# A change to a kernel

A Trainium2 kernel in Tile. Each change is traced through the code before it is run; then its result is given, and at the end why.

## The inputs

The reference program's inputs, by name, type and shape:

~~~text
x: float32 [32, 64, 1024]
itok_B_0_15: int32 [32]
itok_B_3_7: int32 [32]
L0_cond_weights: float32 [16, 64, 64]
L0_ffn_weight: float32 [1024, 1024]
L0_ffn_lora_A: float32 [8, 1024, 16]
L0_ffn_lora_B: float32 [8, 16, 1024]
L0_ffn_gw1: float32 [32, 1024]
L0_ffn_gb1: float32 [32]
L0_ffn_ln_gamma: float32 [32]
L0_ffn_ln_beta: float32 [32]
L0_ffn_gw2: float32 [8, 32]
L0_ffn_gb2: float32 [8]
L1_cond_weight: float32 [8, 1024, 1024]
L1_ffn_w_gate: float32 [2752, 1024]
L1_ffn_w_up: float32 [2752, 1024]
L1_ffn_w_down: float32 [1024, 2752]
~~~

## The kernel

This version passes the check below. Parts that the changes do not touch are left out, as marked.

~~~python
from contextlib import ExitStack
import numpy as np
import concourse.bass as bass
import concourse.tile as tile
from concourse import mybir
from concourse.bass import ds
from concourse._compat import with_exitstack
F32 = mybir.dt.float32
F16 = mybir.dt.float16
F8 = mybir.dt.float8e4
I32 = mybir.dt.int32
AF = mybir.ActivationFunctionType
ALU = mybir.AluOpType
AX = mybir.AxisListType
PSUM = bass.MemoryType.PSUM
DRAM = bass.MemoryType.DRAM
B, S, D = 32, 64, 1024
N = B * S
P = 128
KB = D // P
TB = 512
NTB = N // TB
NE, R = 8, 16
GH = 4 * NE
CAP = float(int(3.0 * N / NE))
NL = 8
SLOTS = 17
E0, EN = 3, 5
I = 2752
NBLK = I // P
NJ = NBLK // 2
EPS = 1e-5
XS = 64.0
WS = 1024.0
DS = 1.0 / WS
PS_ = 1.0 / (XS * WS)
TWS = 8.0
LBS = XS * WS / TWS / R
# ... lines 39 to 58 left out
):
    nc = tc.nc
    V, A, G, T, SY = nc.vector, nc.scalar, nc.gpsimd, nc.tensor, nc.sync
    const = ctx.enter_context(tc.tile_pool(name="const", bufs=1))
    big = ctx.enter_context(tc.tile_pool(name="big", bufs=8))
    stp = ctx.enter_context(tc.tile_pool(name="stp", bufs=4))
    dram = ctx.enter_context(tc.tile_pool(name="dram", bufs=1, space=DRAM))
    x1d = dram.tile([KB // 2, NTB, P, 2, TB], F32, name="x1d")
    y1d = [dram.tile([SLOTS * P + N, w], F16, name=f"y1d{i}") for i, w in enumerate((1024, 512, 512))]
    y1e = dram.tile([SLOTS * P + TB, 512], F16, name="y1e")
    qgd = [dram.tile([P, 7 * 512], F8, name=f"qgd{i}") for i in range(NBLK)]
    qdd = [dram.tile([P, NJ * P], F8, name=f"qdd{i}") for i in range(28)]
    qpd = [dram.tile([P, 4 * P], F8, name=f"qpd{i}") for i in range(4)]
    pos_i = const.tile([1, B], I32, name="pos_i")
    sle_i = const.tile([1, 2, SLOTS], I32, name="sle_i")
    wru_i = const.tile([1, B], I32, name="wru_i")
    pru_i = const.tile([1, B], I32, name="pru_i")
    rare_i = const.tile([1, 1], I32, name="rare_i")
    ones32 = const.tile([P, P], F32, name="ones32")
    V.memset(ones32, 1.0)
    NACC = 44
    acc = const.tile([P, 3, NACC], F32, name="acc")
    V.memset(acc, 0.0)
    thr = const.tile([P, 8], F32, name="thr")
    wmp = ExitStack()
    lwp = wmp.enter_context(tc.tile_pool(name="lwp", bufs=1, side="right"))
    lbs = lwp.tile([P, 2, D], F16, name="lbs")
    tws = lwp.tile([P, 2, N], F16, name="tws")
    def split(hi, lo, src, scale, hi_eng=None, lo_eng=None):
        A.activation(hi, src, AF.Copy, scale=scale)
        (lo_eng or V).scalar_tensor_tensor(lo, src, scale, hi, ALU.mult, ALU.subtract)
    pvals = {}
    def pos_val(eng, b):
        if (eng, b) not in pvals:
            src, top = (pru_i, SLOTS * P + b * S) if eng is SY else (pos_i, min(b * P + S, SLOTS * P - S))
            pvals[(eng, b)] = eng.value_load(src[0:1, b : b + 1], min_val=0, max_val=top)
        return pvals[(eng, b)]
    y0 = {}
    psB = ctx.enter_context(tc.tile_pool(name="psB", bufs=8, space=PSUM))
    l0 = ExitStack()
    l0c = l0.enter_context(tc.tile_pool(name="l0c", bufs=1))
    l0s = l0.enter_context(tc.tile_pool(name="l0s", bufs=3))
    l0g = l0.enter_context(tc.tile_pool(name="l0g", bufs=1))
    agf = l0c.tile([P, KB, 160], F32, name="agf")
    c64 = l0c.tile([P, 1], F32, name="c64")
    V.memset(c64, XS)
    crow = l0c.tile([1, B], I32, name="crow")
    tabf = stp.tile([P, 16, S], F32, tag="st", name="tabf")
    tab = l0c.tile([P, 16, 2, S], F16, name="tab")
    tabw = tab.rearrange("p e h d -> p (e h d)")
    blk = l0c.tile([P, B // 2, 2, P], F16, name="blk")
    V.memset(blk, 0.0)
    ags = l0c.tile([P, KB, 2, 160], F16, name="ags")
    eyes = l0c.tile([P, P], F32, name="eyes")
    gv = l0c.tile([P, 3 * GH + NE * GH + NE], F32, name="gv")
    tmp = l0c.tile([P, N // P, 160], F32, name="tmp")
    NT = N // P
    gb1 = gv[:, 0:GH]
    gam = gv[:, GH : 2 * GH]
    bet = gv[:, 2 * GH : 3 * GH]
    gw2 = gv[:, 3 * GH : 3 * GH + NE * GH].rearrange("p (e j) -> p e j", j=GH)
    gb2 = gv[:, 3 * GH + NE * GH :]
    oh1 = l0g.tile([P, NT, NE], F32, name="oh1")
    oh2 = l0g.tile([P, NT, NE], F32, name="oh2")
    p1 = l0g.tile([P, NT], F32, name="p1")
    p2 = l0g.tile([P, NT], F32, name="p2")
    desc = l0g.tile([P, NE], F32, name="desc")
    for e in range(NE):
        G.memset(desc[:, e : e + 1], float(NE - e))
    epst = l0g.tile([P, 1], F32, name="epst")
    G.memset(epst, EPS)
    def router(t0, nt):
        sh = [P, nt, GH]
        s3 = [P, nt, NE]
        def g(shape, nm):
            return l0s.tile(shape, F32, tag=f"r_{nm}", name=f"{nm}_{t0}", bufs=1)
        bc = lambda v, n: v.unsqueeze(2).to_broadcast([P, nt, n])
        bm = lambda v, n: v.unsqueeze(1).to_broadcast([P, nt, n])
        h = g(sh, "h")
        V.tensor_tensor(h, tmp[:, t0 : t0 + nt, 128:160], bm(gb1, GH), ALU.add)
        mu = g([P, nt], "mu")
        V.tensor_reduce(mu, h, AX.X, ALU.add)
        V.tensor_scalar(mu, mu, 1.0 / GH, None, ALU.mult)
        V.tensor_tensor(h, h, bc(mu, GH), ALU.subtract)
        sq = g(sh, "sq")
        V.tensor_tensor(sq, h, h, ALU.mult)
        var = g([P, nt], "var")
        V.tensor_reduce(var, sq, AX.X, ALU.add)
        yield
        A.activation(var, var, AF.Sqrt, bias=epst, scale=1.0 / GH)
        V.reciprocal(var, var)
        V.tensor_tensor(h, h, bc(var, GH), ALU.mult)
        V.tensor_tensor(h, h, bm(gam, GH), ALU.mult)
        V.tensor_tensor(h, h, bm(bet, GH), ALU.add)
        V.tensor_scalar(h, h, 0.0, None, ALU.max)
        yield
        pr = g([P, nt, NE, GH], "pr")
        V.tensor_tensor(
            pr,
            h.unsqueeze(2).to_broadcast([P, nt, NE, GH]),
            gw2.unsqueeze(1).to_broadcast([P, nt, NE, GH]),
            ALU.mult,
        )
        ga = g(s3, "ga")
        V.tensor_reduce(ga, pr, AX.X, ALU.add)
        V.tensor_tensor(ga, ga, bm(gb2, NE), ALU.add)
        yield
        key = g(s3, "key")
        def top(src, o):
            v = g([P, nt], "v" + o.name[:3])
            V.tensor_reduce(v, src, AX.X, ALU.max)
            V.tensor_tensor(key, src, bc(v, NE), ALU.is_ge)
            V.tensor_tensor(key, key, bm(desc, NE), ALU.mult)
            kv = g([P, nt], "kv")
            V.tensor_reduce(kv, key, AX.X, ALU.max)
            V.tensor_tensor(o[:, t0 : t0 + nt, :], key, bc(kv, NE), ALU.is_equal)
            return v
        v1 = top(ga, oh1)
        g2 = g(s3, "g2")
        V.scalar_tensor_tensor(g2, oh1[:, t0 : t0 + nt, :], -3.0e38, ga, ALU.mult, ALU.add)
        v2 = top(g2, oh2)
        V.tensor_tensor(p2[:, t0 : t0 + nt], v2, v1, ALU.subtract)
    def down(q):
        tb = q // 4
        y = y0[tb]
        cols = slice((q % 4) * P, (q % 4) * P + P)
        pg = psB.tile([P, 2, 160], F32, tag="ps", name=f"pg{q}")
        for k in range(KB):
            T.matmul(pg, y[0][:, k, cols], ags[:, k, :, :], start=(k == 0), stop=False)
            T.matmul(pg[:, 0, :], y[1][:, k, cols], ags[:, k, 0, :], start=False, stop=(k == KB - 1))
        t2 = l0s.tile([P, 160], F32, tag="t2", name=f"t2_{q}")
        A.activation(t2, pg[:, 1, :], AF.Copy, scale=PS_)
        V.scalar_tensor_tensor(tmp[:, q, :], pg[:, 0, :], PS_, t2, ALU.mult, ALU.add)
    def slot_table():
        def t(nm, n=B, dt=F32):
            return l0g.tile([B, n], dt, name=f"s_{nm}")
        def total(v, n, nm):
            ps = psB.tile([P, n], F32, tag="ps", name=f"sp_{nm}")
            T.matmul(ps[0:B], ones32[0:B, 0:B], v, start=True, stop=True)
            return ps[0:B]
        idr_i, idc_i, idcs = t("idr_i", dt=I32), t("idc_i", 1, I32), t("idcs", idc.shape[1])
        SY.dma_start(idr_i, ids.to_broadcast([B, B]))
        SY.dma_start(idc_i, ids.rearrange("o b -> b o"))
        SY.dma_start(idcs, idc)
        low, lowt = idcs[:, 0:B], idcs[:, B : 2 * B]
        bat, sl = idcs[0:1, 2 * B : 3 * B], idcs[:, 3 * B :]
        yield
        idr, idk = t("idr"), t("idk", 1)
        V.tensor_copy(idr, idr_i)
        V.tensor_copy(idk, idc_i)
        eq, m1, m2 = t("eq"), t("m1"), t("m2")
        V.tensor_scalar(eq, idr, idk, None, ALU.is_equal)
        V.tensor_tensor(m1, eq, low, ALU.mult)
        rkp = total(m1, B, "rk")
        rkc = t("rkc", 1)
        V.tensor_tensor(m2, eq, lowt, ALU.mult)
        V.tensor_reduce(rkc, m2, AX.X, ALU.add)
        yield
        rk = t("rk", B + 1)
        V.tensor_copy(rk[:, 0:B], rkp)
        V.tensor_copy(rk[:, B : B + 1], rkc)
        hi_, half, ev = t("hi_", B + 1, I32), t("half", B + 1), t("ev", B + 1)
        V.tensor_copy(hi_, rk)
        V.tensor_scalar(hi_, hi_, 1, None, ALU.bitwise_and)
        V.tensor_copy(half, hi_)
        V.tensor_scalar(ev, half, -1.0, 1.0, ALU.mult, ALU.add)
        evc = ev[:, B : B + 1]
        V.tensor_scalar(m1, low, evc, None, ALU.mult)
        sep = total(m1, B, "se")
        sec = t("sec", 1)
        V.tensor_tensor(m2, lowt, ev[:, 0:B], ALU.mult)
        V.tensor_reduce(sec, m2, AX.X, ALU.add)
        yield
        m3, m4 = t("m3"), t("m4", SLOTS)
        V.tensor_scalar(m3, rk[:, 0:B], -1.0, rkc, ALU.add, ALU.is_equal)
        V.scalar_tensor_tensor(m3, m3, sec, eq, ALU.mult, ALU.mult)
        sop = total(m3, B, "so")
        V.tensor_tensor(idk, idk, evc, ALU.mult)
        V.tensor_scalar(m4, sl, sec, idk, ALU.is_equal, ALU.mult)
        sfp = total(m4, SLOTS, "sf")
        yield
        r = slice(0, 1)
        pf, so, rare, mx, sf = (t(nm, n)[r] for nm, n in (("pf", B), ("so", B), ("rare", 1), ("mx", 1), ("sf", SLOTS)))
        V.tensor_tensor(so, sop[r], half[r, 0:B], ALU.mult)
        V.tensor_tensor(pf, sep[r], ev[r, 0:B], ALU.mult)
        V.tensor_tensor(pf, pf, so, ALU.add)
        V.scalar_tensor_tensor(pf, pf, 2.0, half[r, 0:B], ALU.mult, ALU.add)
        V.tensor_scalar(pf, pf, float(S), float(SLOTS * P - S), ALU.mult, ALU.min)
        V.tensor_copy(pos_i, pf)
        V.tensor_reduce(rare, ev[r, 0:B], AX.X, ALU.add)
        V.tensor_scalar(rare, rare, float(SLOTS), None, ALU.is_gt)
        V.tensor_scalar(so, idr[r], float(E0), None, ALU.is_lt)
        V.tensor_reduce(mx, so, AX.X, ALU.max)
        V.tensor_tensor(rare, rare, mx, ALU.max)
        V.tensor_copy(rare_i, rare)
        V.tensor_tensor(so, bat, pf, ALU.subtract)
        V.scalar_tensor_tensor(pf, so, rare, pf, ALU.mult, ALU.add)
        V.tensor_copy(pru_i, pf)
        V.tensor_scalar(wru_i, idr[r], 256.0, None, ALU.mult)
        V.tensor_scalar(sf, sfp[r], 256.0, -256.0 * E0, ALU.mult, ALU.add)
        V.tensor_scalar(sle_i[:, 0, :], sf, 0.0, None, ALU.max)
        V.tensor_scalar(sle_i[:, 1, :], sf, 0.0, 256.0 * EN, ALU.max, ALU.add)
    def abs_step(i):
        if i < 2 * NBLK:
            s_ = stp.tile([P, 4, 256], F32, tag="st", name=f"ab{i}")
            SY.dma_start(s_, gu[i // 2, :, (i % 2) * 4 : (i % 2) * 4 + 4])
            for m in range(2):
                v = s_[:, :, m * P : m * P + P]
                A.activation(v, v, AF.Abs, accum_out=acc[:, m, i : i + 1])
        elif i == 2 * NBLK:
            s_ = stp.tile([P, KB, P], F32, tag="st", name=f"ab{i}")
            SY.dma_start(s_, gut)
            for m in range(2):
                v = s_[:, :, m * 64 : m * 64 + 64]
                A.activation(v, v, AF.Abs, accum_out=acc[:, m, i : i + 1])
        elif i < 2 * NBLK + 25:
            op, h = divmod(i - 2 * NBLK - 1, 6)
            s_ = stp.tile([P, 8, P], F32, tag="st", name=f"ab{i}")
            if h < 5:
                SY.dma_start(s_, wq[op, :, h * 8 : h * 8 + 8, :])
                A.activation(s_, s_, AF.Abs, accum_out=acc[:, 2, op * 5 + h : op * 5 + h + 1])
            else:
                SY.dma_start(s_[:, 0:4, :], wq[op, :, 40:44, :])
                v = s_[:, 0:4:2, :]
                A.activation(v, v, AF.Abs, accum_out=acc[:, 2, 20 + op : 21 + op])
                v = s_[0:64, 1:4:2, :]
                A.activation(v, v, AF.Abs, accum_out=acc[0:64, 2, 24 + op : 25 + op])
    def tw_block(tb):
        pt = psB.tile([P, 4, P], F32, tag="ps", name=f"pt{tb}")
        for t in range(4):
            T.transpose(pt[:, t, :], tmp[:, tb * 4 + t, 0:128], eyes)
        sl_ = slice(tb * TB, tb * TB + TB)
        pf_ = pt.rearrange("p a b -> p (a b)")
        split(tws[:, 0, sl_], tws[:, 1, sl_], pf_, 1.0)
    wpool = wmp.enter_context(tc.tile_pool(name="wpool", bufs=2, side="right"))
    xtp = wmp.enter_context(tc.tile_pool(name="xtp", bufs=2, side="right"))
    wm = {}
    def load_wm(op):
        wm[op] = wpool.tile([P, 2, KB, 256], F16, tag="wm", name=f"wm{op}")
        for k in (0, 4):
            wf = stp.tile([P, 4, 256], F32, tag="st", name=f"wf{op}_{k}")
            SY.dma_start(wf, wmain[op, :, k : k + 4])
            yield
            split(wm[op][:, 0, k : k + 4], wm[op][:, 1, k : k + 4], wf, WS)
            yield
    def main_steps(op, o, tb):
        ps = psB.tile([P, TB], F32, tag="ps", name=f"ps{op}_{o}_{tb}")
        oc = slice(o * P, o * P + P)
        first = True
        for wh, yh in ((0, 0), (1, 0), (0, 1)):
            for k in range(KB):
                T.matmul(ps, wm[op][:, wh, k, oc], y0[tb][yh][:, k, :], start=first, stop=False)
                first = False
                yield ps
    def main_mm(op, o, tb):
        for ps in main_steps(op, o, tb):
            pass
        return ps
    def lora_mm(ps, op, o, tb):
        oc = slice(op * 256 + o * P, op * 256 + o * P + P)
        tk = slice(tb * TB, tb * TB + TB)
        for i, (wh, yh) in enumerate(((0, 0), (1, 0), (0, 1))):
            T.matmul(ps, lbs[:, wh, oc], tws[:, yh, tk], start=False, stop=(i == 2))
    xtiles = {}
    def finish(ps, op, o, tb):
        if o == 0:
            xtiles[tb] = xtp.tile([P, 2, TB], F32, tag="xt", name=f"xt{op}_{tb}")
            SY.dma_start(xtiles[tb], xt[op, tb])
        xx = xtiles[tb]
        V.scalar_tensor_tensor(xx[:, o, :], ps, PS_, xx[:, o, :], ALU.mult, ALU.add)
        if o == 1:
            G.dma_start(x1d[op, tb], xx)
            hl = xtp.tile([P, 2, 2, TB], F16, tag="hl", name=f"hl{op}_{tb}")
            split(hl[:, 0], hl[:, 1], xx, XS)
            eng = V
            for j in range(TB // S):
                pv = pos_val(eng, tb * (TB // S) + j)
                eng.tensor_copy(xsl[op][:, :, :, ds(pv, S)], hl[:, :, :, j * S : j * S + S])
    bb = nc.cur_bb.bb.instructions
    seen = [len(bb)]
    last_of = {}
    def strict():
        for ins in bb[seen[0] :]:
            e = ins.engine
            if e in (T.engine, V.engine, A.engine, G.engine, SY.engine):
                if e in last_of:
                    tc.add_manual_dep(
                        ins,
                        last_of[e],
                        mybir.DependencyInfo(mybir.DependencyClass.NoSync, mybir.DependencyReason.DATA),
                        reason="strict",
                    )
                last_of[e] = ins.name
        seen[0] = len(bb)
    NQ = B // 2
    xf, xh = {}, {}
    POOL_LO = (6, 8, 10, 12, 14)
    def fetch(q):
        if q < NQ:
            xf[q] = l0s.tile([P, D], F32, tag="xf", name=f"xf{q}", bufs=4)
            SY.dma_start(xf[q], x[q])
    def split_x(q):
        if q >= NQ:
            return
        h = xh[q] = l0s.tile([P, 2, D], F16, tag="xh", name=f"xh{q}")
        A.activation(h[:, 0, :], xf[q], AF.Copy, scale=XS)
        if q in POOL_LO:
            G.tensor_tensor(xf[q], xf[q], c64.to_broadcast([P, D]), ALU.mult)
            G.tensor_tensor(h[:, 1, :], xf[q], h[:, 0, :], ALU.subtract)
        else:
            V.scalar_tensor_tensor(h[:, 1, :], xf[q], XS, h[:, 0, :], ALU.mult, ALU.subtract)
    def mix(q):
        tb = q // 4
        if q % 4 == 0:
            y0[tb] = [big.tile([P, KB, TB], F16, tag="big", name=f"y0_{tb}_{i}") for i in range(2)]
        y, h = y0[tb], xh[q]
        cols = slice((q % 4) * P, (q % 4) * P + P)
        for g in range(2):
            pc = psB.tile([P, 4, P], F32, tag="ps", name=f"pc{q}_{g}")
            for t in range(4):
                tt = slice((g * 4 + t) * P, (g * 4 + t) * P + P)
                T.matmul(pc[:, t, :], h[:, 0, tt], blk[:, q, 0, :], start=True, stop=False)
                T.matmul(pc[:, t, :], h[:, 0, tt], blk[:, q, 1, :], start=False, stop=False)
                T.matmul(pc[:, t, :], h[:, 1, tt], blk[:, q, 0, :], start=False, stop=True)
            split(y[0][:, g * 4 : g * 4 + 4, cols], y[1][:, g * 4 : g * 4 + 4, cols], pc, DS)
    order = [(op, o, tb) for op in range(2) for tb in range(NTB) for o in range(2)]
    order += [
        (op, o, tb) for op, tbs in ((2, (0, 1)), (3, (0, 1)), (3, (2, 3)), (2, (2, 3))) for tb in tbs for o in range(2)
    ]
    LA = 6
    ahead = []
    def ahead_steps():
        for u in order[:LA]:
            for n, ps in enumerate(main_steps(*u)):
                if n == 0:
                    ahead.append((ps, u))
                yield
    fill = ahead_steps()
    def run(gen, n=1):
        for _ in range(n):
            next(gen, None)
    SY.dma_start(tabf, w0)
    SY.dma_start(crow, cond)
    fetch(0)
    fetch(1)
    V.tensor_scalar(crow, crow, 7, None, ALU.logical_shift_left)
    split(tab[:, :, 0, :], tab[:, :, 1, :], tabf, WS)
    for q in range(NQ):
        for h in range(2):
            b = 2 * q + h
            cv = G.value_load(crow[0:1, b : b + 1], min_val=0, max_val=15 * P)
            pr = slice(h * S, h * S + S)
            G.tensor_copy(
                blk[pr, q, :, h * S : h * S + S], tabw[pr, ds(cv, P)].rearrange("p (h d) -> p h d", h=2)
            )
    SY.dma_start(agf, ag)
    fetch(2)
    split_x(0)
    split_x(1)
    SY.dma_start(gv, gvec.to_broadcast([P, gv.shape[1]]))
    wm0, table = load_wm(0), slot_table()
    ai, routers = 0, []
    for q in range(NQ):
        fetch(q + 3)
        if q == 1:
            SY.dma_start(eyes, eye)
            run(wm0)
        if q == 2:
            run(table)
        split_x(q + 2)
        mix(q)
        if q == 0:
            split(ags[:, :, 0, :], ags[:, :, 1, :], agf, WS)
        else:
            down(q - 1)
        if q and q % 4 == 0:
            routers.append(router(q - 4, 4))
        if routers:
            run(routers[-1])
        if q in (2, 3, 4):
            run(wm0)
        if q >= 4:
            run(table)
        if q >= 6:
            run(fill, 6)
        if q == 9:
            lbf = stp.tile([P, D], F32, tag="st", name="lbf")
            SY.dma_start(lbf, lb)
        if q == 11:
            split(lbs[:, 0, :], lbs[:, 1, :], lbf, LBS)
    down(NQ - 1)
    for _ in router(NQ - 4, 4):
        pass
    run(fill, 40)
    A.activation(p2, p2, AF.Exp)
    V.tensor_scalar(p1, p2, 1.0, None, ALU.add)
    V.reciprocal(p1, p1)
    V.tensor_tensor(p2, p2, p1, ALU.mult)
    cn = l0g.tile([P, 2, NE], F32, name="cn")
    V.tensor_reduce(cn[:, 0, :], oh1.rearrange("p t e -> p e t"), AX.X, ALU.add)
    V.tensor_reduce(cn[:, 1, :], oh2.rearrange("p t e -> p e t"), AX.X, ALU.add)
    cp = psB.tile([P, 2 * NE], F32, tag="ps", name="cp")
    T.matmul(cp, ones32, cn.rearrange("p k e -> p (k e)"), start=True, stop=True)
    run(fill, 12)
    al = l0g.tile([P, 2, NE], F32, name="al")
    V.tensor_scalar(al.rearrange("p k e -> p (k e)"), cp, CAP, TWS, ALU.is_le, ALU.mult)
    b3 = lambda v: v.unsqueeze(1).to_broadcast([P, NT, NE])
    c3 = lambda v: v.unsqueeze(2).to_broadcast([P, NT, NE])
    for o, p_, k in ((oh1, p1, 0), (oh2, p2, 1)):
        V.tensor_tensor(o, o, c3(p_), ALU.mult)
        V.tensor_tensor(o, o, b3(al[:, k, :]), ALU.mult)
    V.tensor_tensor(oh1, oh1, oh2, ALU.add)
    for tb in range(NTB):
        tv = tmp[:, tb * 4 : tb * 4 + 4, 0:128].rearrange("p t (e r) -> p t e r", r=R)
        V.tensor_tensor(
            tv, tv, oh1[:, tb * 4 : tb * 4 + 4, :].unsqueeze(3).to_broadcast([P, 4, NE, R]), ALU.mult
        )
    for tb in range(NTB):
        tw_block(tb)
        if tb == 0:
            run(fill, LA * 24)
    strict()
    def scales():
        sm = const.tile([P, 3], F32, name="sm")
        V.tensor_reduce(sm, acc, AX.X, ALU.add)
        tp = psB.tile([P, 3], F32, tag="ps", name="tp")
        T.matmul(tp, ones32, sm, start=True, stop=True)
        V.tensor_scalar(thr[:, 5:8], tp, 1.0 / (I * D), None, ALU.mult)
        tv = const.tile([P, 3], F32, name="tv")
        V.tensor_scalar(tv, thr[:, 5:8], EPS, 0.5, ALU.add, ALU.mult)
        V.tensor_copy(thr3[:, 0:3], tv)
        V.tensor_scalar(thr3[:, 3:6], tv, -1.0, None, ALU.mult)
        V.tensor_tensor(gsc, thr[:, 5:6], thr[:, 6:7], ALU.mult)
        V.tensor_scalar(gsc, gsc, 1.0 / XS, None, ALU.mult)
        V.tensor_scalar(fsc, thr[:, 7:8], -1.0 / XS, None, ALU.mult)
    thr3 = const.tile([P, 6], F32, name="thr3")
    gsc = const.tile([P, 1], F32, name="gsc")
    fsc = const.tile([P, 1], F32, name="fsc")
    wk = {}
    def load_w1(c, k):
        pool, tag = (
            (wkx, "wkx") if (c, k) in ((0, 6), (0, 7), (2, 0), (2, 1))
            else (big2 if (c, k) in ((1, 0), (1, 1), (2, 2), (2, 3)) else big, "big")
        )
        t = pool.tile([P, 2, EN, 256], F16, tag=tag, name=f"wk{c}_{k}")
        wk[(c, k)] = t
        for e, n in ((0, 3), (3, EN - 3)):
            s_ = stp.tile([P, n, 256], F32, tag="st", name=f"w1s{c}_{k}_{e}")
            SY.dma_start(s_, w1[c, k, :, E0 + e : E0 + e + n])
            split(t[:, 0, e : e + n], t[:, 1, e : e + n], s_, WS)
    l0.close()
    xslp = ExitStack()
    xpool = xslp.enter_context(tc.tile_pool(name="xslp", bufs=1))
    wkx = xslp.enter_context(tc.tile_pool(name="wkx", bufs=2))
    xsl = []
    for op in range(4):
        t = xpool.tile([P, 2, 2, SLOTS * P], F16, name=f"xsl{op}")
        G.memset(t.rearrange("p a b c -> p (a b c)").bitcast(F32), 0.0)
        xsl.append(t)
    for ps, u in ahead:
        lora_mm(ps, *u)
        finish(ps, *u)
    run(load_wm(1), 4)
    es = []
    for n_, u in enumerate(order[LA:]):
        op, o, tb = u
        if (op, o) == (1, 0) and tb in (0, 3):
            run(load_wm(2 + tb // 3), 4)
        ps = main_mm(*u)
        lora_mm(ps, *u)
        finish(ps, *u)
        if n_ == 0:
            rare_v = nc.values_load(rare_i[0:1, 0:1], min_val=0, max_val=1)
        for _ in range(4):
            abs_step(ai)
            ai += 1
        if n_ < SLOTS:
            es.append([
                T.value_load(sle_i[0:1, h, n_ : n_ + 1], min_val=h * EN * 256, max_val=(h * EN + EN - 1) * 256)
                for h in range(2)
            ])
    KS = (0, 1, 2, 3, 6, 7, 4, 5)
    for k in KS:
        load_w1(0, k)
    wmp.close()
    YD = ((y1d[0], 0), (y1d[0], 512), (y1d[1], 0), (y1d[2], 0))
    big2 = ctx.enter_context(tc.tile_pool(name="big2", bufs=2, side="right"))
    qsp = ctx.enter_context(tc.tile_pool(name="qsp", bufs=4, side="right"))
    ffa = ctx.enter_context(tc.tile_pool(name="ffa", bufs=2, side="right"))
    cd = ExitStack()
    cdp = cd.enter_context(tc.tile_pool(name="cdp", bufs=2, side="right"))
    def quant(dst, src, m, tag, shape):
        a = ffa.tile(shape, F8, tag="qa", name=f"qa{tag}")
        ins = V.tensor_scalar(a, src, thr3[:, m : m + 1], None, ALU.is_gt, saturate=False)
        if tag[0] == "d":
            tc.keep_in_program_order(ins)
        V.scalar_tensor_tensor(dst, src, thr3[:, 3 + m : 4 + m], a, ALU.is_lt, ALU.subtract, saturate=False)
    A11, A12, A22, S1, S2, S3, S4 = range(7)
    def left_sums(q, a21, only=None):
        sums = (
            (S1, a21, q[A22], ALU.add),
            (S2, q[S1], q[A11], ALU.subtract),
            (S3, q[A11], a21, ALU.subtract),
            (S4, q[A12], q[S2], ALU.subtract),
        )
        for d, a, b, op in sums if only is None else sums[only : only + 1]:
            a, b = (q[v] if isinstance(v, int) else v for v in (a, b))
            ins = G.tensor_tensor(q[d], a, b, op, saturate=False)
            if only is not None:
                tc.keep_in_program_order(ins)
    qg, qx, sp_last = {}, {}, [None]
    def quant_gu(i, h):
        if i not in qg:
            qg[i] = qsp.tile([P, 7, 512], F8, tag="qs", name=f"qg{i}")
            qx[i] = ffa.tile([P, 512], F8, tag="qx", name=f"qx{i}")
        q, a21 = qg[i], qx[i]
        s_ = stp.tile([P, 4, 256], F32, tag="st", name=f"gs{i}_{h}")
        sp_last[0] = SY.dma_start(s_, gu[i, :, h * 4 : h * 4 + 4])
        for m, d in ((0, q[:, A11 + h]), (1, q[:, A22] if h else a21)):
            quant(d.rearrange("p (k o) -> p k o", o=P), s_[:, :, m * P : m * P + P], m, f"g{i}_{h}_{m}", [P, 4, P])
        if h == 1:
            left_sums([q[:, j] for j in range(7)], a21)
            G.dma_start(qgd[i], q.rearrange("p a b -> p (a b)"))
    qtail = const.tile([P, KB, P], F8, name="qtail")
    def quant_tail(h):
        s_ = stp.tile([P, 4, P], F32, tag="st", name=f"gst{h}")
        SY.dma_start(s_, gut[:, h * 4 : h * 4 + 4])
        for m in range(2):
            c_ = slice(m * 64, m * 64 + 64)
            quant(qtail[:, h * 4 : h * 4 + 4, c_], s_[:, :, c_], m, f"gt{h}{m}", [P, 4, 64])
    yt = {}
    def load_y1(tb, part, js):
        k0, k1, src = ((0, 8, y1d[0]), None, (0, 4, y1d[1]), (4, 8, y1d[2] if tb else y1e))[part]
        key = (tb, part // 2)
        if key not in yt:
            yt[key] = (big if tb % 2 else big2).tile([P, KB, TB], F16, tag="big", name=f"yt{tb}_{part // 2}")
        for j in js:
            rv = pos_val(SY, tb * (TB // S) + j)
            SY.dma_start_transpose(yt[key][:, k0:k1, j * S : j * S + S], src[ds(rv, S), :])
    tt = {}
    def combos(tb, c):
        HT = TB // 2
        if c == 0:
            for c_ in range(2):
                tt[(tb, c_)] = big.tile([P, 2, 2, 4, HT], F16, tag="big", name=f"tt{tb}_{c_}")
        for k in range(2):
            z = big.tile([P, 8, HT], F32, tag="big", name=f"zy{tb}_{c}_{k}")
            for r in range(2):
# ... lines 607 to 610 left out
                )
            V.tensor_tensor(z[:, 4:6], z[:, 1:4:2], z[:, 0:3:2], ALU.subtract)
            (V if tb == 0 else G).tensor_tensor(
                z[:, 6:8], z[:, 3:4].to_broadcast([P, 2, HT]), z[:, 1:5:3], ALU.subtract
            )
            V.tensor_tensor(z[:, 5], z[:, 4], z[:, 5], ALU.subtract)
            t = tt[(tb, c)]
            A.activation(t[:, k, 0], z[:, 4:8], AF.Copy)
            V.tensor_tensor(t[:, k, 1], z[:, 4:8], t[:, k, 0], ALU.subtract)
    def rare_ids():
        pks = [psB.tile([S, 256], F32, tag="ps", name=f"pr{c}") for c in range(4)]
        with tc.If(rare_v > 0):
            with tc.tile_pool(name="rp", bufs=2, side="right") as rp:
                for b in range(B):
                    wv = SY.value_load(wru_i[0:1, b : b + 1], min_val=0, max_val=(NL - 1) * 256)
                    t0 = b % (TB // S) * S
                    for k in range(KB):
                        xr_ = rp.tile([P, S], F32, tag="rx", name=f"rx{b}_{k}")
                        SY.dma_start(xr_, x1d[k // 2, b // (TB // S), :, k % 2, t0 : t0 + S])
                        xs = rp.tile([P, 2, S], F16, tag="rh", name=f"rh{b}_{k}")
                        split(xs[:, 0], xs[:, 1], xr_, XS)
                        s_ = stp.tile([P, 4, 256], F32, tag="st", name=f"rs{b}_{k}")
                        SY.dma_start(s_, w1[:, k].rearrange("c p e o -> p c (e o)")[:, :, ds(wv, 256)])
                        wr = cdp.tile([P, 2, 4, 256], F16, tag="yo", name=f"wr{b}_{k}")
                        split(wr[:, 0], wr[:, 1], s_, WS)
                        for c in range(4):
                            for i, (xi, wi) in enumerate(((0, 0), (0, 1), (1, 0))):
                                T.matmul(
                                    pks[c], xs[:, xi, :], wr[:, wi, c], start=(k == 0 and i == 0), stop=(k == KB - 1 and i == 2)
                                )
                    for c in range(4):
                        yo = rp.tile([S, 2, 256], F16, tag="ro", name=f"ro{c}_{b}")
                        split(yo[:, 0, :], yo[:, 1, :], pks[c], DS)
                        yd, c0 = YD[c]
                        r0 = SLOTS * P + b * S
                        for yd_, c_ in ((yd, c0),) + (((y1e, 0),) if c == 3 and b < TB // S else ()):
                            G.dma_start(yd_[r0 : r0 + S, c_ : c_ + 512], yo.rearrange("p h o -> p (h o)"))
    NC = 4
    NPRE = tuple(range(NBLK))
    pre = [lambda h=h: quant_tail(h) for h in range(2)] + [lambda i=i, h=h: quant_gu(i, h) for i in NPRE for h in range(2)]
    share = {0: (0, 4, 4, 4, 0), 1: (3, 3, 3, 3, 0), 2: (3, 3, 3, 3, 0), 3: (3, 3, 3, 3, 0)}
    for c in range(NC):
# ... lines 653 to 656 left out
        for gi, (g0, gn) in enumerate(((0, 4), (4, 4), (8, 3), (11, 3), (14, 3))):
# ... lines 658 to 660 left out
            pss = [psB.tile([P, 256], F32, tag="ps", name=f"pk{c}_{g0 + j}") for j in range(gn)]
# ... lines 662 to 678 left out
            yo = cdp.tile([P, 4, 2, 256], F16, tag="yo", name=f"yo{c}_{g0}")
# ... lines 680 to 699 left out
    HT = TB // 2
    inp = ctx.enter_context(tc.tile_pool(name="inp", bufs=8))
    plp = ctx.enter_context(tc.tile_pool(name="plp", bufs=2))
    qdp = ctx.enter_context(tc.tile_pool(name="qdp", bufs=12))
    xrp = ctx.enter_context(tc.tile_pool(name="xrp", bufs=2))
    ORDER = (1, 2, 5, 6, 7, 3, 4)
    PROD = {
        1: (A11, "B11"), 6: (S2, "T2"), 2: (A12, "B21"), 5: (S1, "T1"), 7: (S3, "T3"), 3: (S4, "B22"), 4: (A22, "T4"),
    }
    TI = {"T1": 0, "T4": 1, "T3": 2, "T2": 3}
    QI = {"B11": 0, "B21": 1, "B22": 2, "T1": 3, "T4": 4, "T3": 5, "T2": 6}
    qd, qpl = {}, {}
    for tb in range(NTB):
        def bsrc(which, kb, hl):
            c, k = kb // 2, kb % 2
            if which[0] == "T":
                return tt[(tb, c)][:, k, hl, TI[which], :]
            r, n = int(which[1]) - 1, int(which[2]) - 1
            return yt[(tb, r)][:, c * 4 + hl * 2 + k, n * HT : n * HT + HT]
        def new_ps(nm):
            return psB.tile([P, 2, HT], F32, tag="ps", name=f"{nm}_{tb}")
        def get_q(i):
            if tb == 0 and i not in NPRE:
                for h in range(2):
                    quant_gu(i, h)
            else:
                qg[i] = qsp.tile([P, 7, 512], F8, tag="qs", name=f"qh{tb}_{i}")
                sp_last[0] = SY.dma_start(qg[i].rearrange("p a b -> p (a b)"), qgd[i])
        def quant_d(op, prev):
            q = [None] * 7
            nm = lambda j: f"qd{op}_{j}"
            qpl[op] = plp.tile([P, 4, P], F8, tag="qpl", name=f"qpl_{op}", bufs=3)
            a21 = qdp.tile([P, NJ, P], F8, tag="qd", name=nm("x"))
            for j in (A11, A12, A22, S1, S2, S3, S4):
                q[j] = qdp.tile([P, NJ, P], F8, tag="qd", name=nm(j))
            qd[op] = q
            for n, d in ((0, q[A11]), (1, q[A12]), (3, q[A22]), (2, a21)):
                for h in range(2):
                    s_ = stp.tile([P, 5, P], F32, tag="st", name=f"ds{op}_{n}_{h}")
# ... lines 739 to 741 left out
            s_ = stp.tile([P, 4, P], F32, tag="st", name=f"ds{op}_p")
# ... lines 743 to 752 left out
        def put_d(op):
            tc.keep_in_program_order(SY.dma_start(qpd[op], qpl[op].rearrange("p a b -> p (a b)")))
            for j in (A11, A12, A22, S1, S2, S3, S4):
                tc.keep_in_program_order(SY.dma_start(qdd[op * 7 + j], qd[op][j].rearrange("p a b -> p (a b)")))
        def load_d(op):
            nm = lambda j: f"qe{tb}_{op}_{j}"
            qpl[op] = plp.tile([P, 4, P], F8, tag="qpl", name=f"qpe{tb}_{op}", bufs=3)
            SY.dma_start(qpl[op].rearrange("p a b -> p (a b)"), qpd[op])
            qd[op] = [None] * 7
            for j in (A11, A12, A22, S1, S2, S3, S4):
                qd[op][j] = qdp.tile([P, NJ, P], F8, tag="qd", name=nm(j))
                SY.dma_start(qd[op][j].rearrange("p a b -> p (a b)"), qdd[op * 7 + j])
        def quant_down():
            for op, prev in ((1, None), (2, 1), (3, 2), (0, 3)):
                yield from quant_d(op, prev)
            put_d(0)
# ... lines 769 to 776 left out
        for gi, g in enumerate(groups):
# ... lines 778 to 785 left out
            z = big.tile([P, 8, HT], F32, tag="big", name=f"z{tb}_{gi}")
# ... lines 787 to 822 left out
            if nb == 2:
                qt = (big if gi >= 8 else inp).tile(
# ... lines 825 to 827 left out
                def finish_pair(z=z, qt=qt, za=za, zb=zb):
                    V.tensor_tensor(z[:, 4:6], zb, za, ALU.subtract)
                    (V if tb == 0 else G).tensor_tensor(z[:, 6:8], z[:, 3:4].to_broadcast([P, 2, HT]), z[:, 0:5:4], ALU.subtract)
                    V.tensor_tensor(z[:, 5], z[:, 4], z[:, 5], ALU.subtract)
                    tc.keep_in_program_order(A.activation(qt[:, 0], z[:, 1:8], AF.Copy, scale=gsc))
                    tc.keep_in_program_order(
                        V.scalar_tensor_tensor(qt[:, 1], z[:, 1:8], gsc, qt[:, 0], ALU.mult, ALU.subtract)
                    )
                pend.append(finish_pair)
            else:
                last = plp.tile([P, 2, 2, HT], F16, tag="last", name=f"last{tb}")
                A.activation(last[:, 0], z[:, 0:2], AF.Copy, scale=gsc)
                V.scalar_tensor_tensor(last[:, 1], z[:, 0:2], gsc, last[:, 0], ALU.mult, ALU.subtract)
        tail = plp.tile([P, TB], F16, tag="tail", name=f"tail{tb}")
        pt = psB.tile([P, TB], F32, tag="ps", name=f"pt{tb}")
# ... lines 843 to 848 left out
        gt_ = xrp.tile([P, TB], F32, tag="gt", name=f"gt{tb}", bufs=1)
# ... lines 850 to 855 left out
        for op in range(4):
            if op + 1 < 4:
                load_d(op + 1)
            xr = xrp.tile([P, 2, 2, HT], F32, tag="xr", name=f"xr{tb}_{op}")
            SY.dma_start(xr.rearrange("p r n t -> p r (n t)"), x1d[op, tb])
            z = big.tile([P, 8, HT], F32, tag="big", name=f"zd{tb}_{op}")
            def plain(dst, r, n, start):
                cols = slice(n * HT, n * HT + HT)
                for i, (w_, m_) in enumerate(((2 * r, last[:, 0, n]), (2 * r, last[:, 1, n]), (2 * r + 1, tail[:, cols]))):
                    T.matmul(dst, qpl[op][:, w_, :], m_, start=(start and i == 0), stop=(i == 2))
            def put(dst, pk):
                V.scalar_tensor_tensor(dst, pk, fsc, dst, ALU.mult, ALU.add)
# ... lines 868 to 902 left out
            if tb + 1 < NTB:
                if op in (1, 2):
                    combos(tb + 1, op - 1)
                if op == 3:
                    for i in groups[0]:
                        qg[i] = qsp.tile([P, 7, 512], F8, tag="qs", name=f"qh{tb + 1}_{i}")
                        SY.dma_start(qg[i].rearrange("p a b -> p (a b)"), qgd[i])
def kernel(**inputs):
# ... lines 911 to 960 left out
    args = [
        nc.dram_tensor(k, v.shape, mybir.dt.from_np(v.dtype), kind="ExternalInput").ap() for k, v in arrs.items()
    ]
    oap = nc.dram_tensor("out_0", (KB // 2, NTB, P, 2, TB), F32, kind="ExternalOutput").ap()
# ... lines 965 to 970 left out
~~~

## The check

Each version is built for the chip and then run in the instruction-level simulator with its race detector on. The run must end, and the outputs must be finite and agree with the reference within bounds. A version can fail by a data race, a semaphore race, a deadlock, NaN or inf, wrong values, a read of memory that it has not written, or a refusal by the build. The simulator fills memory that was never written with NaN and refuses most reads of bytes that still belong to an earlier tile. Tile gives a tile its slot at its first write; tiles of one tag take their slots in the order in which the code first writes them, while other ready work may be reordered; a deadlock over slots is found when the kernel is built.

## Change 1, to the kernel above

~~~diff
--- before.py
+++ after.py
@@ -136,48 +136,65 @@
         bm = lambda v, n: v.unsqueeze(1).to_broadcast([P, nt, n])
         h = g(sh, "h")
         V.tensor_tensor(h, tmp[:, t0 : t0 + nt, 128:160], bm(gb1, GH), ALU.add)
+        yield
         mu = g([P, nt], "mu")
         V.tensor_reduce(mu, h, AX.X, ALU.add)
-        V.tensor_scalar(mu, mu, 1.0 / GH, None, ALU.mult)
-        V.tensor_tensor(h, h, bc(mu, GH), ALU.subtract)
+        yield
+        V.scalar_tensor_tensor(h, bc(mu, GH), -1.0 / GH, h, ALU.mult, ALU.add)
+        yield
         sq = g(sh, "sq")
         V.tensor_tensor(sq, h, h, ALU.mult)
+        yield
         var = g([P, nt], "var")
         V.tensor_reduce(var, sq, AX.X, ALU.add)
         yield
         A.activation(var, var, AF.Sqrt, bias=epst, scale=1.0 / GH)
+        yield
         V.reciprocal(var, var)
+        yield
         V.tensor_tensor(h, h, bc(var, GH), ALU.mult)
+        yield
         V.tensor_tensor(h, h, bm(gam, GH), ALU.mult)
+        yield
         V.tensor_tensor(h, h, bm(bet, GH), ALU.add)
+        yield
+        pr = g([P, nt, NE, GH], "pr")
         V.tensor_scalar(h, h, 0.0, None, ALU.max)
         yield
-        pr = g([P, nt, NE, GH], "pr")
         V.tensor_tensor(
             pr,
             h.unsqueeze(2).to_broadcast([P, nt, NE, GH]),
             gw2.unsqueeze(1).to_broadcast([P, nt, NE, GH]),
             ALU.mult,
         )
+        yield
         ga = g(s3, "ga")
         V.tensor_reduce(ga, pr, AX.X, ALU.add)
+        yield
         V.tensor_tensor(ga, ga, bm(gb2, NE), ALU.add)
         yield
         key = g(s3, "key")
         def top(src, o):
             v = g([P, nt], "v" + o.name[:3])
             V.tensor_reduce(v, src, AX.X, ALU.max)
+            yield
             V.tensor_tensor(key, src, bc(v, NE), ALU.is_ge)
+            yield
             V.tensor_tensor(key, key, bm(desc, NE), ALU.mult)
+            yield
             kv = g([P, nt], "kv")
             V.tensor_reduce(kv, key, AX.X, ALU.max)
+            yield
             V.tensor_tensor(o[:, t0 : t0 + nt, :], key, bc(kv, NE), ALU.is_equal)
+            yield
             return v
-        v1 = top(ga, oh1)
+        v1 = yield from top(ga, oh1)
         g2 = g(s3, "g2")
         V.scalar_tensor_tensor(g2, oh1[:, t0 : t0 + nt, :], -3.0e38, ga, ALU.mult, ALU.add)
-        v2 = top(g2, oh2)
+        yield
+        v2 = yield from top(g2, oh2)
         V.tensor_tensor(p2[:, t0 : t0 + nt], v2, v1, ALU.subtract)
+        yield
     def down(q):
         tb = q // 4
         y = y0[tb]
@@ -192,10 +209,6 @@
     def slot_table():
         def t(nm, n=B, dt=F32):
             return l0g.tile([B, n], dt, name=f"s_{nm}")
-        def total(v, n, nm):
-            ps = psB.tile([P, n], F32, tag="ps", name=f"sp_{nm}")
-            T.matmul(ps[0:B], ones32[0:B, 0:B], v, start=True, stop=True)
-            return ps[0:B]
         idr_i, idc_i, idcs = t("idr_i", dt=I32), t("idc_i", 1, I32), t("idcs", idc.shape[1])
         SY.dma_start(idr_i, ids.to_broadcast([B, B]))
         SY.dma_start(idc_i, ids.rearrange("o b -> b o"))
@@ -205,59 +218,102 @@
         yield
         idr, idk = t("idr"), t("idk", 1)
         V.tensor_copy(idr, idr_i)
+        yield
         V.tensor_copy(idk, idc_i)
+        yield
         eq, m1, m2 = t("eq"), t("m1"), t("m2")
         V.tensor_scalar(eq, idr, idk, None, ALU.is_equal)
+        yield
         V.tensor_tensor(m1, eq, low, ALU.mult)
-        rkp = total(m1, B, "rk")
+        yield
         rkc = t("rkc", 1)
         V.tensor_tensor(m2, eq, lowt, ALU.mult)
+        yield
         V.tensor_reduce(rkc, m2, AX.X, ALU.add)
+        yield
+        for _ in range(4):
+            yield
+        rkp = psB.tile([P, B], F32, tag="ps", name="rkp")[0:B]
+        T.matmul(rkp, ones32[0:B, 0:B], m1, start=True, stop=True)
         yield
         rk = t("rk", B + 1)
         V.tensor_copy(rk[:, 0:B], rkp)
+        yield
         V.tensor_copy(rk[:, B : B + 1], rkc)
+        yield
         hi_, half, ev = t("hi_", B + 1, I32), t("half", B + 1), t("ev", B + 1)
         V.tensor_copy(hi_, rk)
+        yield
         V.tensor_scalar(hi_, hi_, 1, None, ALU.bitwise_and)
+        yield
         V.tensor_copy(half, hi_)
+        yield
         V.tensor_scalar(ev, half, -1.0, 1.0, ALU.mult, ALU.add)
+        yield
         evc = ev[:, B : B + 1]
         V.tensor_scalar(m1, low, evc, None, ALU.mult)
-        sep = total(m1, B, "se")
+        yield
         sec = t("sec", 1)
         V.tensor_tensor(m2, lowt, ev[:, 0:B], ALU.mult)
+        yield
         V.tensor_reduce(sec, m2, AX.X, ALU.add)
         yield
         m3, m4 = t("m3"), t("m4", SLOTS)
         V.tensor_scalar(m3, rk[:, 0:B], -1.0, rkc, ALU.add, ALU.is_equal)
+        yield
         V.scalar_tensor_tensor(m3, m3, sec, eq, ALU.mult, ALU.mult)
-        sop = total(m3, B, "so")
+        yield
         V.tensor_tensor(idk, idk, evc, ALU.mult)
+        yield
         V.tensor_scalar(m4, sl, sec, idk, ALU.is_equal, ALU.mult)
-        sfp = total(m4, SLOTS, "sf")
-        yield
+        yield
+        for _ in range(4):
+            yield
+        sp = psB.tile([P, 2 * B + SLOTS], F32, tag="ps", name="sp")
+        sep, sop, sfp = sp[0:B, 0:B], sp[0:B, B : 2 * B], sp[0:B, 2 * B :]
+        for d, v in ((sep, m1), (sop, m3), (sfp, m4)):
+            T.matmul(d, ones32[0:B, 0:B], v, start=True, stop=True)
+            yield
         r = slice(0, 1)
         pf, so, rare, mx, sf = (t(nm, n)[r] for nm, n in (("pf", B), ("so", B), ("rare", 1), ("mx", 1), ("sf", SLOTS)))
         V.tensor_tensor(so, sop[r], half[r, 0:B], ALU.mult)
+        yield
         V.tensor_tensor(pf, sep[r], ev[r, 0:B], ALU.mult)
+        yield
         V.tensor_tensor(pf, pf, so, ALU.add)
+        yield
         V.scalar_tensor_tensor(pf, pf, 2.0, half[r, 0:B], ALU.mult, ALU.add)
+        yield
         V.tensor_scalar(pf, pf, float(S), float(SLOTS * P - S), ALU.mult, ALU.min)
+        yield
         V.tensor_copy(pos_i, pf)
+        yield
         V.tensor_reduce(rare, ev[r, 0:B], AX.X, ALU.add)
+        yield
         V.tensor_scalar(rare, rare, float(SLOTS), None, ALU.is_gt)
+        yield
         V.tensor_scalar(so, idr[r], float(E0), None, ALU.is_lt)
+        yield
         V.tensor_reduce(mx, so, AX.X, ALU.max)
+        yield
         V.tensor_tensor(rare, rare, mx, ALU.max)
+        yield
         V.tensor_copy(rare_i, rare)
+        yield
         V.tensor_tensor(so, bat, pf, ALU.subtract)
+        yield
         V.scalar_tensor_tensor(pf, so, rare, pf, ALU.mult, ALU.add)
+        yield
         V.tensor_copy(pru_i, pf)
+        yield
         V.tensor_scalar(wru_i, idr[r], 256.0, None, ALU.mult)
+        yield
         V.tensor_scalar(sf, sfp[r], 256.0, -256.0 * E0, ALU.mult, ALU.add)
+        yield
         V.tensor_scalar(sle_i[:, 0, :], sf, 0.0, None, ALU.max)
+        yield
         V.tensor_scalar(sle_i[:, 1, :], sf, 0.0, 256.0 * EN, ALU.max, ALU.add)
+        yield
     def abs_step(i):
         if i < 2 * NBLK:
             s_ = stp.tile([P, 4, 256], F32, tag="st", name=f"ab{i}")
@@ -336,7 +392,7 @@
                 eng.tensor_copy(xsl[op][:, :, :, ds(pv, S)], hl[:, :, :, j * S : j * S + S])
     bb = nc.cur_bb.bb.instructions
     seen = [len(bb)]
-    last_of = {}
+    last_of, last_ins = {}, {}
     def strict():
         for ins in bb[seen[0] :]:
             e = ins.engine
@@ -349,14 +405,19 @@
                         reason="strict",
                     )
                 last_of[e] = ins.name
+                last_ins[e] = ins
         seen[0] = len(bb)
     NQ = B // 2
-    xf, xh = {}, {}
-    POOL_LO = (6, 8, 10, 12, 14)
+    xf, xh, routers, tables = {}, {}, [], []
+    POOL_LO = (8, 10, 12, 14)
     def fetch(q):
         if q < NQ:
             xf[q] = l0s.tile([P, D], F32, tag="xf", name=f"xf{q}", bufs=4)
             SY.dma_start(xf[q], x[q])
+    def slack():
+        for gen in (routers, tables, routers):
+            if gen:
+                run(gen[0])
     def split_x(q):
         if q >= NQ:
             return
@@ -381,6 +442,7 @@
                 T.matmul(pc[:, t, :], h[:, 0, tt], blk[:, q, 1, :], start=False, stop=False)
                 T.matmul(pc[:, t, :], h[:, 1, tt], blk[:, q, 0, :], start=False, stop=True)
             split(y[0][:, g * 4 : g * 4 + 4, cols], y[1][:, g * 4 : g * 4 + 4, cols], pc, DS)
+            slack()
     order = [(op, o, tb) for op in range(2) for tb in range(NTB) for o in range(2)]
     order += [
         (op, o, tb) for op, tbs in ((2, (0, 1)), (3, (0, 1)), (3, (2, 3)), (2, (2, 3))) for tb in tbs for o in range(2)
@@ -397,6 +459,7 @@
     def run(gen, n=1):
         for _ in range(n):
             next(gen, None)
+    A.activation(p1[:, 0:1], epst, AF.Sqrt)
     SY.dma_start(tabf, w0)
     SY.dma_start(crow, cond)
     fetch(0)
@@ -415,40 +478,42 @@
     fetch(2)
     split_x(0)
     split_x(1)
+    split(ags[:, :, 0, :], ags[:, :, 1, :], agf, WS)
     SY.dma_start(gv, gvec.to_broadcast([P, gv.shape[1]]))
-    wm0, table = load_wm(0), slot_table()
-    ai, routers = 0, []
+    wm0 = load_wm(0)
+    ai = 0
     for q in range(NQ):
         fetch(q + 3)
         if q == 1:
             SY.dma_start(eyes, eye)
             run(wm0)
-        if q == 2:
-            run(table)
+            tables.append(slot_table())
+            run(tables[0])
+        if q in (4, 8, 12):
+            for r_ in routers:
+                run(r_, 99)
+            routers[:] = [router(q - 4, 4)]
         split_x(q + 2)
+        slack()
         mix(q)
-        if q == 0:
-            split(ags[:, :, 0, :], ags[:, :, 1, :], agf, WS)
-        else:
+        if q:
             down(q - 1)
-        if q and q % 4 == 0:
-            routers.append(router(q - 4, 4))
-        if routers:
-            run(routers[-1])
+            slack()
         if q in (2, 3, 4):
             run(wm0)
-        if q >= 4:
-            run(table)
         if q >= 6:
             run(fill, 6)
+            abs_step(ai)
+            ai += 1
         if q == 9:
             lbf = stp.tile([P, D], F32, tag="st", name="lbf")
             SY.dma_start(lbf, lb)
         if q == 11:
             split(lbs[:, 0, :], lbs[:, 1, :], lbf, LBS)
+    run(tables[0], 99)
     down(NQ - 1)
-    for _ in router(NQ - 4, 4):
-        pass
+    run(routers[0], 99)
+    run(router(NQ - 4, 4), 99)
     run(fill, 40)
     A.activation(p2, p2, AF.Exp)
     V.tensor_scalar(p1, p2, 1.0, None, ALU.add)
@@ -477,6 +542,8 @@
         tw_block(tb)
         if tb == 0:
             run(fill, LA * 24)
+    wm1 = load_wm(1)
+    run(wm1, 4)
     strict()
     def scales():
         sm = const.tile([P, 3], F32, name="sm")
@@ -518,7 +585,6 @@
     for ps, u in ahead:
         lora_mm(ps, *u)
         finish(ps, *u)
-    run(load_wm(1), 4)
     es = []
     for n_, u in enumerate(order[LA:]):
         op, o, tb = u
@@ -530,7 +596,8 @@
         if n_ == 0:
             rare_v = nc.values_load(rare_i[0:1, 0:1], min_val=0, max_val=1)
         for _ in range(4):
-            abs_step(ai)
+            with tc.issue_after(last_ins[A.engine]):
+                abs_step(ai)
             ai += 1
         if n_ < SLOTS:
             es.append([
~~~

### Trace

1. Hunks in order.
 - `router`: one yield per vector instruction. The mean scaling is folded into a `scalar_tensor_tensor` on `h`, and `top` becomes a sub-generator. Touches `l0s` tags `r_*` and reads `tmp`.
 - `slot_table`: `total` is removed. One `psB` tile `rkp` and one shared `psB` tile `sp` of 2*32+17 = 81 columns appear, with yields throughout.
 - `strict`: also fills `last_ins`.
 - `POOL_LO` loses 6. `table` becomes a list, `tables`. `slack()` steps router, table, router.
 - `mix`: calls `slack()` after each of its two groups.
 - A `Sqrt` activation on `epst` into `p1[:, 0:1]` is added before the loop.
 - The `ags` split moves before the loop.
 - Loop: router creation moves ahead of `split_x`, `slack()` is called around `mix` and `down`, and `abs_step` is called from q = 6.
 - After the loop: drains of the table and routers.
 - `load_wm(1)` moves before `strict()`, and later `abs_step` calls run under `tc.issue_after`.

2. Mean folding. `V.scalar_tensor_tensor(h, bc(mu, GH), -1.0 / GH, h, ALU.mult, ALU.add)` gives sum * (-1/32) + h, which is h minus the mean. `GH` = 4*8 = 32, so shapes are [P, 4, 32] on both tensor inputs. Output and in1 are the same bytes at the same index. The value equals the old pair of instructions.

3. `top` as a sub-generator. `v1 = yield from top(ga, oh1)` receives `v` through the return. The tags are `r_voh1` and `r_voh2`, so v1 survives the second call. `key` and `kv` are reused one after the other, and the `bufs=1` slot of `kv` frees after its `is_equal`. Only one router is meant to be live, since `run(r_, 99)` drains the old one first. The body yields about 29 times, below 99. This closes.

4. `slot_table` data. Does m1 survive to the right matmul? The first m1 is eq*low. `T.matmul(rkp, ..., m1, ...)` comes before `V.tensor_scalar(m1, low, evc, None, ALU.mult)`, so program order gives a write-after-read edge. The second m1 is not rewritten before `(sep, m1)`. m3 and m4 each reach their final value before the `sp` loop. Values hold.

5. `sp` shares one bank among three matmuls with `start=True`, on partitions 0 to 31, columns 0-31, 32-63 and 64-80. The Trainium skill's PSUM page says such a start clears bits for the whole bank in the quadrants written, but not the data. Each group is a single matmul, so nothing later adds onto a cleared column and the three results stand. 81 fp32 is 324 bytes, within one 2 KiB bank.

6. PSUM slots. `ahead` holds tiles while `sp` lives. The fill runs 6 steps per q from 6 to 15, that is 60 steps of 24 per unit, so 3 tiles are held by the end of the loop. `sp` makes 4, leaving 4 for `pc` and `pg`. `run(tables[0], 99)` ends the table before `run(fill, 40)`. No slot cycle appears.

7. Fill operands. Unit 0 starts at q = 6 and needs `wm[0]`. `run(wm0)` at q = 1, 2, 3, 4 gives DMA, split, DMA, split, so it is complete at q = 4. Unit 2 needs `y0[1]` at q = 14, which mix(7) finished. Closed.

8. Router start time: does the first step of `router(q - 4, 4)` come after every `tmp` row that it reads? At q = 4 the code runs `routers[:] = [router(q - 4, 4)]`, which is router(0, 4). Then come `split_x(6)` and `slack()`. `slack` walks `(routers, tables, routers)`, and each non-empty list gets `run(gen[0])`. The first `next` executes the body down to its first yield:
 `V.tensor_tensor(h, tmp[:, t0 : t0 + nt, 128:160], bm(gb1, GH), ALU.add)`
 with t0 = 0 and nt = 4. This reads `tmp[:, 0:4, 128:160]`, rows 0, 1, 2 and 3.

9. Who writes those rows? `down(q)` ends with `V.scalar_tensor_tensor(tmp[:, q, :], ...)`. The loop has `if q: down(q-1)` after `mix(q)`. By hand: q = 0 none; q = 1 down(0); q = 2 down(1); q = 3 down(2); q = 4 slack, mix(4) with two more slacks, and only then down(3). At the first slack of q = 4 rows 0, 1 and 2 are written and row 3 is not. `tmp = l0c.tile([P, N // P, 160], F32, name="tmp")` has no memset in the printed lines, and it is one tile with `bufs=1`, so no earlier pass fills row 3. In the version before the change the router was appended and first run after `down(q - 1)`, and that order covered row 3.

10. Could scheduling repair it? Dependencies are formed from the order in which the code issues instructions. The read of `tmp[:, 3, 128:160]` comes first and the write from down(3) comes after, so the edge is a write-after-read that keeps the write behind the read. On every schedule the read precedes the only writer. The tile already has its slot from down(0), so its placement does not stop the instruction. The bytes of row 3 are 128*4 of each partition's slice, at offset (3*160+128)*4 = 2432, inside the tile and untouched.

11. Repetition at other trips. At q = 8, router(4, 4) reads rows 4 to 7 while down(7) comes later in the same trip. At q = 12, row 11 is missing likewise. The last router(12, 4) runs after `down(NQ - 1)` and is sound. So three of the four routers read a row before it is written.

12. Consequence. Memory never written reads as NaN, so `h` for token group 3 becomes NaN and flows to `mu`, `var` and the gate scores. The cause and the first event is the unwritten read. NaN is what follows from it.

13. Remaining places. `epst` is memset before the `Sqrt`, and p1 is later fully rewritten. The `ags` split follows the `agf` DMA and precedes down(0). `abs_step` takes 10 calls in the loop and 4 * 26 later; indices past 66 fall through every branch, and its `acc` columns stay below 44. `last_ins` is filled by `strict()` before its use. `load_wm(1)` takes the second `wpool` slot of two. `run` is defined before any call to `slack`.

14. Weighing. The certain fault is the read of row 3 of `tmp` at q = 4, met on every schedule and before any later effect. The other places close. The forecast is a failure through a read of never-written memory, with NaN on the way as the neighbouring label for the same event.

Verdict before the run: it reads memory that it has not written, or goes out of bounds (chance of passing: 3 in 100).

### Result

The version read memory that it had not written, or went out of bounds.

~~~text
RuntimeError: Attempt to read data for sbuf tensor tmp_162 (id: 25) accessed memory that's partially uninitialized
~~~

## Trying a fix

Steps 8 to 11 found this fault. The message's `tmp_162` is the tile `tmp`; 162 and 25 are a name suffix and an id. "Partially uninitialized" fits rows 0 to 2 written, row 3 missing at q = 4. The drain and creation belong after `down(q - 1)`.

~~~diff
--- before.py
+++ after.py
@@ -490,8 +490,4 @@
             tables.append(slot_table())
             run(tables[0])
-        if q in (4, 8, 12):
-            for r_ in routers:
-                run(r_, 99)
-            routers[:] = [router(q - 4, 4)]
         split_x(q + 2)
         slack()
@@ -499,4 +495,8 @@
         if q:
             down(q - 1)
+            if q in (4, 8, 12):
+                for r_ in routers:
+                    run(r_, 99)
+                routers[:] = [router(q - 4, 4)]
             slack()
         if q in (2, 3, 4):
~~~

At q = 4, 8 and 12 the new router now first runs after `down(q - 1)`, so rows 3, 7 and 11 of `tmp` are written before its read. The old router still takes its slack steps and is drained before the new one, so the `r_` tags with one slot stay sequential. No tile is added. The remaining risk is a fault behind the first: the early `abs_step` and `load_wm(1)`, or the `issue_after` edges. These seem sound in the printed lines. Chance of passing: 85 in 100.

The patched version passed the check.

The run confirms that the router's first read now follows the last write of its rows; the patched version was not run on a chip. It cures the fault. At q = 4, 8 and 12 it gives up the router steps of the three `slack()` calls before `down(q - 1)`. "The old router still takes its slack steps" is false there: none exists at q = 4, and later ones have taken all 26. Moving `down(q - 1)` ahead of the first `slack()` would also put the write before the read, but that was not run.

## Why change 1 failed

The deciding rule is Tile's: dependencies follow the order of issue, so a write issued after a read can only be held behind it.

A chip would be harmed (not run): it would read leftover bytes for rows 3, 7 and 11, and the counts in `cn` could spread the error to other tokens, where a wrong count crosses `CAP`.

The trace in hindsight. The forecast was right, by the right cause. Steps 8 to 10 decided it.

Step 3 is false in "The body yields about 29 times": the count is 14 up to `gb2`, 5 in each `top`, one after `g2` and one at the end, 26 in all, still below 99.

Step 6 overcounts in "`sp` makes 4, leaving 4": the table takes one step at q = 1 and then four a trip, so the last read of `sp`, at its step 49, is issued at q = 12, when two fill tiles are held. The third is first written at q = 14. So `sp` makes at most 3 and leaves 5; the conclusion that no slot cycle appears stands.

Step 10 is false in "128*4 of each partition's slice": columns 128 to 159 are 32 fp32, 32*4 = 128 bytes; the offset 2432 is right.

Step 12's "becomes NaN and flows to `mu`" did not happen: the simulator refused the read first. The patched version passed, so no second fault was hidden from this check behind the first.

To carry over. When a consumer generator's first step moves earlier in a software-pipelined loop, list the rows that step reads and find the trip and line that issues the last write of each. A range ending at q - 1 is unsafe while `down(q - 1)` still lies ahead in the same trip.
